# A change to a kernel

A Trainium2 kernel in Tile for eight cores. Each change is traced through the code before it is run; then its result is given, and at the end why.

## The inputs

From the reference program:

~~~python
kernel_name = 'mk_sandwich_d1_jaxref_r8_531cce'
~~~

The reference program's inputs, by name, type and shape, before any split over the cores:

~~~text
L0_attn_x: bfloat16 [4, 1024, 128]
L0_attn_wq: bfloat16 [128, 32]
L0_attn_bq: bfloat16 [32]
L0_attn_wqc: bfloat16 [32, 0]
L0_attn_bqc: bfloat16 [0]
L0_attn_wqr: bfloat16 [128, 128]
L0_attn_bqr: bfloat16 [128]
L0_attn_wkv: bfloat16 [128, 32]
L0_attn_bkv: bfloat16 [32]
L0_attn_wkr: bfloat16 [128, 128]
L0_attn_bkr: bfloat16 [128]
L0_attn_wkc: bfloat16 [32, 0]
L0_attn_bkc: bfloat16 [0]
L0_attn_wv: bfloat16 [32, 128]
L0_attn_bv: bfloat16 [128]
L0_attn_wo: bfloat16 [128, 128]
L0_attn_bo: bfloat16 [128]
L0_ffn_ln_scale: bfloat16 [128]
L0_ffn_ln_bias: bfloat16 [128]
L0_ffn_gate_w: bfloat16 [8, 128]
L0_ffn_Wg: bfloat16 [8, 128, 256]
L0_ffn_Wu: bfloat16 [8, 128, 256]
L0_ffn_Wd: bfloat16 [8, 256, 128]
L0_ffn_sWg: bfloat16 [128, 256]
L0_ffn_sWu: bfloat16 [128, 256]
L0_ffn_sWd: bfloat16 [256, 128]
~~~

## The kernel

This version passes the check below. Lines that stand in the diff are not repeated here, as marked.

~~~python
import math
import numpy as np
import ml_dtypes
import concourse.bass as bass
import concourse.tile as tile
from concourse import mybir
F32 = mybir.dt.float32
BF16 = mybir.dt.bfloat16
ACT = mybir.ActivationFunctionType
ALU = mybir.AluOpType
NE = 8
SCALE = 1.0 / math.sqrt(8.0)
def input_shard_spec():
    return {"L0_attn_x": (("core_a", "core_b"), None, None)}
def _tables():
    inv = 1.0 / 10000.0 ** (np.arange(0, 128, 2, dtype=np.float32) / 128)
    ang = np.arange(1024, dtype=np.float32)[:, None] * inv[None, :]
    emb = np.concatenate([ang, ang], axis=-1)
    cos = np.cos(emb).T.astype(np.float32)
    sin = np.sin(emb).T.astype(np.float32)
    sin[:64] *= -1.0
    cs = np.stack([cos, sin], axis=1)
    own = cs.reshape(128, 2, 4, 2, 2, 64)
    csk = cs.reshape(128, 2, 4, 256)
    csm = np.stack([np.concatenate([csk, own[:, :, :, :, h, :].reshape(128, 2, 4, 128)], axis=3).transpose(0, 2, 1, 3)
                    for h in range(2)])
    k = np.arange(128)[:, None]
    c = np.arange(128)[None, :]
    m = (c >= k).astype(np.float32)
    dm = np.stack([m[:, :64], m[:, 64:]])
    bf = ml_dtypes.bfloat16
    return csm.astype(bf), dm.astype(bf)
def kernel(tc, ins, outs):
    nc = tc.nc
    out = outs[0]
    g = {k: ins["L0_" + k] for k in (
        "attn_x", "attn_wqr", "attn_bqr", "attn_wkv", "attn_bkv", "attn_wkr", "attn_bkr",
        "attn_wv", "attn_bv", "attn_wo", "attn_bo", "ffn_ln_scale", "ffn_ln_bias",
        "ffn_gate_w", "ffn_Wg", "ffn_Wu", "ffn_Wd", "ffn_sWg", "ffn_sWu", "ffn_sWd")}
    x = g["attn_x"]
    csm_np, dm_np = _tables()
    csm_d = nc.inline_tensor(csm_np, name="csm_tab")
    dm_d = nc.inline_tensor(dm_np, name="dm_tab")
    idb_d = nc.inline_tensor(np.eye(128).astype(ml_dtypes.bfloat16), name="idb_tab")
    idf_d = nc.inline_tensor(np.eye(128).astype(np.float32), name="idf_tab")
# ... lines 46 to 59 stand in the diff
        def T(shape, dt, name):
            return cst.tile(shape, dt, name=name)
# ... lines 62 to 106 stand in the diff
        WD = T([128, 9, 2, 128], BF16, "WD")
        nc.sync.dma_start(out=WG[:, 8, :], in_=g["ffn_sWg"][:, :])
        nc.sync.dma_start(out=WU[:, 8, :], in_=g["ffn_sWu"][:, :])
        nc.sync.dma_start(out=WD[:, 8], in_=g["ffn_sWd"][:, :].rearrange("(i p) d -> p i d", p=128))
        nc.sync.dma_start(out=WG[:, 0:8, :], in_=g["ffn_Wg"].rearrange("n e i -> e n i"))
# ... lines 112 to 233 stand in the diff
            return kq[32 * r:32 * r + 32, j // 2, 128 * (j % 2):128 * (j % 2) + 128]
        def groups_of(c):
            per_m = [[(m, j, 2 * c if j <= 2 * c else 2 * c + 1, 128 if j <= 2 * c else 64) for j in range(2 * c + 2)] for m in range(4)]
            if c == 0:
                gs = [per_m[0] + per_m[1], per_m[2] + per_m[3]]
            elif c == 1:
                gs = per_m
            elif c == 2:
                gs = []
                for h in range(2):
                    gs += [per_m[2 * h][0:4], per_m[2 * h + 1][0:4], per_m[2 * h][4:6] + per_m[2 * h + 1][4:6]]
            else:
                gs = []
                for m in range(4):
                    gs += [per_m[m][0:4], per_m[m][4:8]]
            res = []
            for gr in gs:
                o, lst = 0, []
                for (m, j, q0, w) in gr:
                    lst.append((m, j, q0, w, o))
# ... lines 254 to 299 stand in the diff
            v = wrk.tile([128, 1], F32, name=name + "v")
            r_ = wrk.tile([128, 1], F32, name=name + "r")
            nc.vector.bn_stats(s6[:], src)
            nc.vector.bn_aggr(m2[:], s6[:])
# ... lines 304 to 345 stand in the diff
            nc.vector.reduce_sum(z[:], ex[:], axis=mybir.AxisListType.X)
# ... lines 347 to 386 stand in the diff
                                                 remote_sem=recv, repeat="R p f -> S p R f")
            cc.wait_inc(recv, inc, acquire=[ev[:]])
        ov = out.rearrange("b (c a h r) e -> b h a r c e", a=2, h=2, r=64)
        for s in range(8):
            for a in range(2):
                eng = nc.sync if a == 0 else nc.scalar
                eng.dma_start(out=ov[s // 2, s % 2, a], in_=ev[64 * a:64 * a + 64, s, :, :])
~~~

## The check

Each version is built for the chip and then run in the instruction-level simulator with its race detector on. The run must end, and the outputs must be finite and agree with the reference within bounds. A version can fail by a data race, a semaphore race, a deadlock, NaN or inf, wrong values, a read of memory that it has not written, or a refusal by the build. The simulator fills memory that was never written with NaN and refuses most reads of bytes that still belong to an earlier tile. Tile gives a tile its slot at its first write; tiles of one tag take their slots in the order in which the code first writes them, while other ready work may be reordered; a deadlock over slots is found when the kernel is built. The race detector takes semaphore waits and drains, with what follows from them, as order. Queue order serves between TensorE's matmuls and transposes, except in the row-tile case below; on another engine it does not order a compute instruction's write after an earlier compute instruction's read, whatever the distance. It also counts as data races, when nothing orders them, two engines on one PSUM bank and 32-partition quadrant, reads included; two matmuls from different row tiles of one tiling mode into one bank and quadrant; and two Pool instructions in which different Q7 cores both read or both write the same 16 partitions, the cores being counted from each operand's start partition. A wait on an engine's compute instruction covers its earlier compute instructions. Most reads of SBUF or PSUM bytes last written under another tensor's name are refused, padding included.

## Change 1, to the kernel above

~~~diff
--- before.py
+++ after.py
@@ -46,14 +46,16 @@
     pm = np.zeros((128, 4), np.float32)
     for p in range(128):
         pm[p, (p // 8) % 4] = 1.0
-    pm_d = nc.inline_tensor(pm, name="pm_tab")
+    pm_d = nc.inline_tensor(np.repeat(pm[:, :, None], 128, axis=2).astype(ml_dtypes.bfloat16), name="pm_tab")
     half = nc.sync.partition_id() % 2
     half_pe = nc.tensor.partition_id() % 2
     from contextlib import ExitStack
     with ExitStack() as es:
+        es.enter_context(tc.manual_schedule(engines={mybir.EngineType.PE, mybir.EngineType.Activation,
+                                                     mybir.EngineType.DVE, mybir.EngineType.Pool, mybir.EngineType.SP}))
         cst = es.enter_context(tc.sbuf_pool(name="cst", bufs=1))
         wrk = es.enter_context(tc.sbuf_pool(name="wrk", bufs=2))
-        ppool = es.enter_context(tc.sbuf_pool(name="pp", bufs=6))
+        ppool = es.enter_context(tc.sbuf_pool(name="pp", bufs=8))
         big = es.enter_context(tc.psum_pool(name="big", bufs=2))
         accp = es.enter_context(tc.psum_pool(name="accp", bufs=1))
         sml = es.enter_context(tc.psum_pool(name="sml", bufs=3))
@@ -62,45 +64,52 @@
         xk = T([128, 8, 128], BF16, "xk")
         xr = x[0].rearrange("(j p) e -> p j e", p=128)
         idb = T([128, 128], BF16, "idb")
-        wk = T([128, 2, 128], BF16, "wk")
-        wq = T([128, 2, 128], BF16, "wq")
+        wk = T([128, 192], BF16, "wk")
+        wq = T([128, 192], BF16, "wq")
         csm = T([128, 4, 2, 384], BF16, "csm")
-        brow = T([1, 2, 2, 128], BF16, "brow")
-        bkv = T([1, 32], BF16, "bkv")
-        wkv = T([128, 32], BF16, "wkv")
-        wv = T([33, 128], BF16, "wv")
+        rowa = T([4, 128], BF16, "rowa")
+        rowb = T([10, 128], BF16, "rowb")
+        wkv = T([128, 128], BF16, "wkv")
+        wv = T([128, 128], BF16, "wv")
         xo = T([128, 4, 128], BF16, "xo")
         dm = T([128, 64], BF16, "dm")
-        pmk = T([128, 4], F32, "pmk")
+        pmk = T([128, 4, 128], BF16, "pmk")
         idf = T([128, 128], F32, "idf")
         wob = T([128, 128], BF16, "wob")
         bo1 = T([1, 128], BF16, "bo1")
-        rows = T([10, 128], BF16, "rows")
+        vz = T([128, 8, 4, 160], BF16, "vz")
+        epsc = T([128, 1], F32, "epsc")
+        dum = T([128, 1], F32, "dum")
+        nc.gpsimd.memset(epsc[:], 1e-5)
+        nc.gpsimd.memset(rowa[:], 0.0)
+        nc.gpsimd.memset(wkv[:], 0.0)
+        nc.gpsimd.memset(wv[:], 0.0)
+        nc.vector.memset(vz[:].bitcast(F32), 0.0)
         nc.sync.dma_start(out=xk[:, 0:2, :], in_=xr[:, 0:2, :])
         nc.scalar.dma_start(out=xk[:, 2:4, :], in_=xr[:, 2:4, :])
-        nc.sync.dma_start(out=wk[:, 0, :], in_=g["attn_wkr"][:, :])
+        nc.sync.dma_start(out=wk[:, 0:128], in_=g["attn_wkr"][:, :])
         nc.scalar.dma_start(out=idb[:], in_=idb_d[:, :])
-        nc.gpsimd.dma_start(out=brow[:, 0, 0, :], in_=g["attn_bkr"][:].unsqueeze(0))
-        nc.gpsimd.dma_start(out=brow[:, 1, 0, :], in_=g["attn_bqr"][:].unsqueeze(0))
-        nc.scalar.dma_start(out=wq[:, 0, :], in_=g["attn_wqr"][:, :])
+        nc.gpsimd.dma_start(out=rowa[0:1, :], in_=g["attn_bkr"][:].unsqueeze(0))
+        nc.gpsimd.dma_start(out=rowa[1:2, :], in_=g["attn_bqr"][:].unsqueeze(0))
+        nc.gpsimd.dma_start(out=rowa[2:3, 0:32], in_=g["attn_bkv"][:].unsqueeze(0))
+        nc.gpsimd.dma_start(out=rowa[3:4, :], in_=g["attn_bv"][:].unsqueeze(0))
+        nc.scalar.dma_start(out=wq[:, 0:128], in_=g["attn_wqr"][:, :])
         nc.sync.dma_start(out=csm[:, 0], in_=csm_d[bass.ds(half, 1), :, 0].squeeze(0))
         nc.scalar.dma_start(out=xk[:, 4:8, :], in_=xr[:, 4:8, :])
         nc.sync.dma_start(out=csm[:, 1], in_=csm_d[bass.ds(half, 1), :, 1].squeeze(0))
-        nc.scalar.dma_start(out=wkv[:], in_=g["attn_wkv"][:, :])
+        nc.scalar.dma_start(out=wkv[:, 0:32], in_=g["attn_wkv"][:, :])
+        nc.sync.dma_start(out=pmk[:], in_=pm_d[:, :, :])
+        nc.scalar.dma_start(out=wv[0:32, :], in_=g["attn_wv"][:, :])
         nc.sync.dma_start(out=csm[:, 2:4], in_=csm_d[bass.ds(half, 1), :, 2:4].squeeze(0))
-        nc.gpsimd.dma_start(out=bkv[:], in_=g["attn_bkv"][:].unsqueeze(0))
-        nc.scalar.dma_start(out=wv[0:32, :], in_=g["attn_wv"][:, :])
-        nc.scalar.dma_start(out=wv[32:33, :], in_=g["attn_bv"][:].unsqueeze(0))
-        nc.sync.dma_start(out=pmk[:], in_=pm_d[:, :])
         nc.sync.dma_start(out=dm[:], in_=dm_d[bass.ds(half, 1), :, :].squeeze(0))
+        nc.sync.dma_start(out=wob[:], in_=g["attn_wo"][:, :])
+        nc.sync.dma_start(out=bo1[:], in_=g["attn_bo"][:].unsqueeze(0))
+        nc.sync.dma_start(out=rowb[0:8, :], in_=g["ffn_gate_w"][:, :])
+        nc.sync.dma_start(out=rowb[8:9, :], in_=g["ffn_ln_scale"][:].unsqueeze(0))
+        nc.sync.dma_start(out=rowb[9:10, :], in_=g["ffn_ln_bias"][:].unsqueeze(0))
         xov = x[0].rearrange("(c a h r) e -> h a r c e", a=2, h=2, r=64)
         for a in range(2):
             nc.sync.dma_start(out=xo[64 * a:64 * a + 64, :, :], in_=xov[bass.ds(half, 1), a].squeeze(0))
-        nc.sync.dma_start(out=wob[:], in_=g["attn_wo"][:, :])
-        nc.sync.dma_start(out=bo1[:], in_=g["attn_bo"][:].unsqueeze(0))
-        nc.sync.dma_start(out=rows[0:8, :], in_=g["ffn_gate_w"][:, :])
-        nc.sync.dma_start(out=rows[8:9, :], in_=g["ffn_ln_scale"][:].unsqueeze(0))
-        nc.sync.dma_start(out=rows[9:10, :], in_=g["ffn_ln_bias"][:].unsqueeze(0))
         nc.sync.dma_start(out=idf[:], in_=idf_d[:, :])
         WG = T([128, 9, 256], BF16, "WG")
         WU = T([128, 9, 256], BF16, "WU")
@@ -112,122 +121,135 @@
         nc.sync.dma_start(out=WU[:, 0:8, :], in_=g["ffn_Wu"].rearrange("n e i -> e n i"))
         for i in range(2):
             nc.sync.dma_start(out=WD[:, 0:8, i, :], in_=g["ffn_Wd"][:, 128 * i:128 * i + 128, :].rearrange("n p d -> p n d"))
-        mhalf = T([128, 8], F32, "mhalf")
-        nc.gpsimd.memset(mhalf[:], -0.5)
-        oneb = T([1, 256], BF16, "oneb")
-        nc.gpsimd.memset(oneb[:], 1.0)
-        ckv = T([33, 1024], BF16, "ckv")
-        nc.vector.memset(ckv[32:33, :], 1.0)
-        for i in range(2):
-            for w_ in (wk, wq):
-                nc.gpsimd.tensor_copy(w_[:, 1, 64 * i:64 * i + 64], w_[:, 0, 64 - 64 * i:128 - 64 * i])
-            nc.gpsimd.tensor_copy(brow[:, :, 1, 64 * i:64 * i + 64], brow[:, :, 0, 64 - 64 * i:128 - 64 * i])
         st = T([128, 8, 6], F32, "st")
         mv = T([128, 8, 2], F32, "mv")
         rs = T([128, 8], F32, "rs")
-        ve = T([128, 8], F32, "ve")
+        sd = T([128, 8], F32, "sd")
         xn = T([128, 8, 128], BF16, "xn")
         xnT = T([128, 8, 128], BF16, "xnT")
         xnv = xnT[:].rearrange("p j (h r) -> p j h r", h=2)
         kq = T([128, 4, 384], BF16, "kq")
         qz = T([128, 4, 512], BF16, "qz")
-        vz = T([128, 8, 4, 160], BF16, "vz")
-        def st_ln(s):
+        ckv = T([128, 1024], BF16, "ckv")
+        cola = T([128, 6], F32, "cola")
+        nc.scalar.activation(dum[:], epsc[:], ACT.Sqrt)
+        def st_stats(s):
             for j in (2 * s, 2 * s + 1):
                 nc.vector.bn_stats(st[:, j, :], xk[:, j, :])
+            for j in (2 * s, 2 * s + 1):
                 nc.vector.bn_aggr(mv[:, j, :], st[:, j, :])
             sl = slice(2 * s, 2 * s + 2)
-            nc.vector.tensor_scalar(ve[:, sl], mv[:, sl, 1], 1e-5, None, ALU.add)
-            nc.gpsimd.tensor_tensor(rs[:, sl], ve[:, sl], mhalf[:, sl], ALU.pow)
+            nc.scalar.activation(sd[:, sl], mv[:, sl, 1], ACT.Sqrt, bias=epsc[:])
+        tps = {}
         def st_norm(s):
             sl = slice(2 * s, 2 * s + 2)
+            nc.vector.reciprocal(rs[:, sl], sd[:, sl])
             tp = sml.tile([128, 2, 128], BF16, name="tp", tag="sml")
             for i in range(2):
                 j = 2 * s + i
                 nc.vector.tensor_scalar(xn[:, j, :], xk[:, j, :], mv[:, j, 0:1], rs[:, j:j + 1], ALU.subtract, ALU.mult)
                 nc.tensor.transpose(tp[:, i, :], xn[:, j, :], idb[:])
             nc.scalar.copy(xnT[:, sl, :], tp[:])
-        def st_rope(s):
+        tt = {}
+        def st_mm(s):
             ab = big.tile([128, 2, 512], F32, name="ab", tag="big")
-            for i in range(2):
-                for (w_, n, c0, rhs) in ((wk, 0, 0, xnT[:, 2 * s:2 * s + 2, :]),
-                                         (wq, 1, 256, xnv[:, 2 * s:2 * s + 2, bass.ds(half_pe, 1), :])):
-                    wd = 256 if n == 0 else 128
-                    nc.tensor.matmul(ab[:, i, c0:c0 + wd], lhsT=w_[:, i, :], rhs=rhs, start=True, stop=False)
-                    nc.tensor.matmul(ab[:, i, c0:c0 + wd], lhsT=brow[:, n, i, :], rhs=oneb[:, 0:wd], start=False, stop=True)
+            for i in (1, 0):
+                for (w_, c0, wd, rhs) in ((wk, 0, 256, xnT[:, 2 * s:2 * s + 2, :]),
+                                          (wq, 256, 128, xnv[:, 2 * s:2 * s + 2, bass.ds(half_pe, 1), :])):
+                    nc.tensor.matmul(ab[:, i, c0:c0 + wd], lhsT=w_[:, 64 * i:64 * i + 128], rhs=rhs, start=True, stop=True)
+            bt = wrk.tile([128, 384], BF16, name="bt")
             t1 = wrk.tile([128, 384], BF16, name="t1")
             t2 = wrk.tile([128, 384], BF16, name="t2")
-            nc.vector.tensor_tensor(t1[:], ab[:, 0, 0:384], csm[:, s, 0, :], ALU.mult)
-            nc.vector.tensor_tensor(t2[:], ab[:, 1, 0:384], csm[:, s, 1, :], ALU.mult)
-            sm = sml.tile([128, 384], F32, name="sm", tag="sml")
-            nc.tensor.matmul(sm[:], lhsT=idb[:], rhs=t1[:], start=True, stop=False)
-            nc.tensor.matmul(sm[:], lhsT=idb[:], rhs=t2[:], start=False, stop=True)
-            nc.scalar.activation(kq[:, s, :], sm[:], ACT.Gelu)
-            for m in range(4):
-                nc.vector.tensor_scalar(qz[:, m, 128 * s:128 * s + 128], kq[:, s, 256:384], pmk[:, m:m + 1], None, ALU.mult)
-        def st_v(s):
-            nc.gpsimd.memset(vz[:, 2 * s:2 * s + 2].bitcast(F32), 0.0)
+            nc.scalar.activation(bt[:, 0:256], ab[:, 1, 0:256], ACT.Identity, bias=cola[:, 4:5])
+            nc.scalar.activation(bt[:, 256:384], ab[:, 1, 256:384], ACT.Identity, bias=cola[:, 5:6])
+            nc.gpsimd.tensor_tensor(t2[:], bt[:], csm[:, s, 1, :], ALU.mult)
+            nc.vector.scalar_tensor_tensor(t1[:, 0:256], in0=ab[:, 0, 0:256], scalar=cola[:, 0:1], in1=csm[:, s, 0, 0:256], op0=ALU.add, op1=ALU.mult)
+            nc.vector.scalar_tensor_tensor(t1[:, 256:384], in0=ab[:, 0, 256:384], scalar=cola[:, 1:2], in1=csm[:, s, 0, 256:384], op0=ALU.add, op1=ALU.mult)
             cv = sml.tile([128, 512], F32, name="cv", tag="sml")
-            nc.tensor.matmul(cv[0:32, 256:512], lhsT=wkv[:], rhs=xnT[:, 2 * s:2 * s + 2, :], start=True, stop=False)
-            nc.tensor.matmul(cv[0:32, 256:512], lhsT=bkv[:], rhs=oneb[:], start=False, stop=True)
-            nc.scalar.activation(ckv[0:32, 256 * s:256 * s + 256], cv[0:32, 256:512], ACT.Gelu)
+            nc.tensor.matmul(cv[:, 256:512], lhsT=wkv[:], rhs=xnT[:, 2 * s:2 * s + 2, :], start=True, stop=True)
+            tt[s] = (t1, t2, cv)
+        def st_gelu(s):
+            t1, t2, cv = tt[s]
+            nc.vector.tensor_add(t1[:], t1[:], t2[:])
+            nc.scalar.activation(ckv[:, 256 * s:256 * s + 256], cv[:, 256:512], ACT.Gelu, bias=cola[:, 2:3])
+            nc.scalar.activation(kq[:, s, :], t1[:], ACT.Gelu)
             for i in range(2):
                 j = 2 * s + i
                 nc.tensor.matmul(cv[:, 128 * i:128 * i + 128], lhsT=ckv[:, 128 * j:128 * j + 128], rhs=wv[:], start=True, stop=True)
+            nc.gpsimd.tensor_tensor(qz[:, :, 128 * s:128 * s + 128], kq[:, s, 256:384].unsqueeze(1).to_broadcast([128, 4, 128]), pmk[:], ALU.mult)
+        def st_v(s):
+            t1, t2, cv = tt[s]
             for i in range(2):
                 j = 2 * s + i
-                nc.vector.tensor_copy(vz[:, j].rearrange("p r (m w) -> p r m w", w=40)[:, :, :, 0:8],
-                                      cv[:, 128 * i:128 * i + 128].rearrange("p (r m d) -> p r m d", r=4, m=4))
-        st_ln(0)
-        st_norm(0)
-        st_ln(1)
-        st_rope(0)
-        st_norm(1)
-        st_ln(2)
-        st_rope(1)
-        st_norm(2)
-        st_ln(3)
-        st_v(0)
-        st_rope(2)
-        st_norm(3)
-        st_v(1)
-        st_rope(3)
-        st_v(2)
-        st_v(3)
+                nc.scalar.copy(vz[:, j].rearrange("p r (m w) -> p r m w", w=40)[:, :, :, 0:8],
+                               cv[:, 128 * i:128 * i + 128].rearrange("p (r m d) -> p r m d", r=4, m=4))
         em = T([128, 4, 32], BF16, "em")
+        ones = T([128, 128], F32, "ones")
+        mhalf = T([128, 8], F32, "mhalf")
+        ebase = T([128, 8], F32, "ebase")
+        mr8 = T([128, 4, 8], F32, "mr8")
         nc.gpsimd.memset(em[:], 0.0)
         for m in range(4):
             nc.gpsimd.memset(em[:, m, 8 * m:8 * m + 8], 1.0)
+        nc.gpsimd.memset(ones[:], 1.0)
+        nc.gpsimd.memset(mhalf[:], -0.5)
+        nc.gpsimd.memset(ebase[:], math.e)
+        nc.gpsimd.memset(mr8[:], 3.0e38)
+        nc.gpsimd.tensor_copy(wk[:, 128:192], wk[:, 0:64])
+        nc.gpsimd.tensor_copy(wq[:, 128:192], wq[:, 0:64])
+        st_stats(0)
+        st_stats(1)
+        st_norm(0)
+        ca_ps = sml.tile([128, 4], BF16, name="ca_ps", tag="sml")
+        nc.tensor.transpose(ca_ps[:], rowa[:], idb[0:4, 0:4])
+        nc.vector.tensor_copy(cola[:, 0:4], ca_ps[:])
+        nc.vector.tensor_copy(cola[0:64, 4:6], cola[64:128, 0:2])
+        nc.vector.tensor_copy(cola[64:128, 4:6], cola[0:64, 0:2])
+        st_stats(2)
+        st_mm(0)
+        st_norm(1)
+        st_stats(3)
+        st_mm(1)
+        st_norm(2)
+        st_gelu(0)
+        st_mm(2)
+        st_norm(3)
+        st_gelu(1)
+        st_v(0)
+        st_mm(3)
+        st_gelu(2)
+        st_v(1)
+        st_gelu(3)
+        st_v(2)
+        st_v(3)
         wst = T([128, 6], F32, "wst")
         wmv = T([128, 2], F32, "wmv")
         wo32 = T([128, 128], F32, "wo32")
-        nc.vector.bn_stats(wst[:], wob[:])
-        nc.vector.bn_aggr(wmv[:], wst[:])
-        nc.vector.tensor_scalar(wo32[:], wob[:], wmv[:, 0:1], None, ALU.subtract)
+        bo32 = T([1, 128], F32, "bo32")
+        colb = T([128, 10], F32, "colb")
+        gws = T([128, 8], F32, "gws")
+        gwl = T([128, 8], F32, "gwl")
+        gcb = T([128, 8], F32, "gcb")
         bst = T([1, 6], F32, "bst")
         bmv = T([1, 2], F32, "bmv")
-        bo32 = T([1, 128], F32, "bo32")
-        nc.vector.bn_stats(bst[:], bo1[:])
-        nc.vector.bn_aggr(bmv[:], bst[:])
-        nc.vector.tensor_scalar(bo32[:], bo1[:], bmv[:, 0:1], None, ALU.subtract)
-        ones = T([128, 128], F32, "ones")
-        nc.gpsimd.memset(ones[:], 1.0)
-        ebase = T([128, 8], F32, "ebase")
-        nc.gpsimd.memset(ebase[:], math.e)
-        mr8 = T([128, 4, 8], F32, "mr8")
-        nc.gpsimd.memset(mr8[:], 3.0e38)
-        cols_ps = sml.tile([128, 10], BF16, name="cols_ps", tag="sml")
-        nc.tensor.transpose(cols_ps[:], rows[:], idb[0:10, 0:10])
-        cols = T([128, 10], F32, "cols")
-        nc.vector.tensor_copy(cols[:], cols_ps[:])
-        gws = T([128, 8], F32, "gws")
-        gwl = T([128, 8], F32, "gwl")
-        nc.vector.tensor_scalar(gws[:], cols[:, 0:8], cols[:, 8:9], None, ALU.mult)
-        nc.vector.tensor_scalar(gwl[:], cols[:, 0:8], cols[:, 9:10], None, ALU.mult)
-        gc_ps = sml.tile([128, 8], F32, name="gc_ps", tag="sml")
-        nc.tensor.matmul(gc_ps[:], lhsT=ones[:], rhs=gwl[:], start=True, stop=True)
-        gcb = T([128, 8], F32, "gcb")
-        nc.vector.tensor_copy(gcb[:], gc_ps[:])
+        def consts():
+            nc.vector.bn_stats(wst[:], wob[:])
+            nc.vector.bn_aggr(wmv[:], wst[:])
+            nc.vector.tensor_scalar(wo32[:], wob[:], wmv[:, 0:1], None, ALU.subtract)
+            nc.vector.bn_stats(bst[:], bo1[:])
+            nc.vector.bn_aggr(bmv[:], bst[:])
+            nc.vector.tensor_scalar(bo32[:], bo1[:], bmv[:, 0:1], None, ALU.subtract)
+            cb_ps = sml.tile([128, 10], BF16, name="cb_ps", tag="sml")
+            nc.tensor.transpose(cb_ps[:], rowb[:], idb[0:10, 0:10])
+            bw_ps = sml.tile([1, 128], F32, name="bw_ps", tag="sml")
+            nc.tensor.matmul(bw_ps[:], lhsT=cola[:, 3:4], rhs=wo32[:], start=True, stop=True)
+            nc.vector.tensor_copy(colb[:], cb_ps[:])
+            nc.vector.tensor_add(bo32[:], bo32[:], bw_ps[:])
+            nc.vector.tensor_scalar(gws[:], colb[:, 0:8], colb[:, 8:9], None, ALU.mult)
+            nc.vector.tensor_scalar(gwl[:], colb[:, 0:8], colb[:, 9:10], None, ALU.mult)
+            gc_ps = sml.tile([128, 8], F32, name="gc_ps", tag="sml")
+            nc.tensor.matmul(gc_ps[:], lhsT=ones[:], rhs=gwl[:], start=True, stop=True)
+            nc.vector.tensor_copy(gcb[:], gc_ps[:])
         yb = T([128, 4, 128], BF16, "yb")
         ev = T([128, 8, 4, 128], BF16, "ev")
         def kT(r, j):
@@ -254,46 +276,38 @@
                     o += w
                 res.append((lst, o))
             return res
-        def attention(c):
-            acc = accp.tile([128, 2, 128], F32, name="acc")
-            started = [False] * 4
-            gs = groups_of(c)
-            def av(lst, Ps, lastg):
-                for idx, (m, j, q0, w, off) in enumerate(lst):
-                    c0 = 64 * (q0 - 2 * c)
-                    for t in range(2):
-                        for r in range(4):
-                            lw = vz[:, j, r, 32 * m:32 * m + 32] if t == 0 else em[:, m, :]
-                            nc.tensor.matmul(acc[32 * r:32 * r + 32, t, c0:128], lhsT=lw, rhs=Ps[r // 2][:, r % 2, off:off + w],
-                                             start=not started[r], stop=(lastg and idx == len(lst) - 1 and t == 1),
-                                             skip_group_check=True)
-                            started[r] = True
-            prev = None
-            for gi, (lst, W) in enumerate(gs):
-                Ps = []
-                for rp in range(2):
-                    S = big.tile([128, 2, 512], F32, name="S", tag="big")
-                    P = ppool.tile([128, 2, 512], BF16, name="P")
-                    for (m, j, q0, w, off) in lst:
-                        for i in range(2):
-                            r = 2 * rp + i
-                            nc.tensor.matmul(S[:, i, off:off + w], lhsT=kT(r, j),
-                                             rhs=qz[32 * r:32 * r + 32, m, 64 * q0:64 * q0 + w], start=True, stop=True)
-                    nc.scalar.activation(P[:, :, 0:W], S[:, :, 0:W], ACT.Exp, scale=SCALE)
-                    for (m, j, q0, w, off) in lst:
-                        if j == 2 * c:
-                            dv = P[:, :, off:off + 256].rearrange("p i (b w) -> p i b w", w=128)[:, :, :, 0:64]
-                            nc.gpsimd.tensor_tensor(dv, dv, dm[:].unsqueeze(1).unsqueeze(1).to_broadcast([128, 2, 2, 64]), ALU.mult)
-                    Ps.append(P)
-                if prev is not None:
-                    av(*prev, False)
-                prev = (lst, Ps)
-            av(*prev, True)
-            rden = wrk.tile([128, 128], F32, name="rden")
-            oT = wrk.tile([128, 128], F32, name="oT")
-            nc.vector.reciprocal(rden[:], acc[:, 1, :])
-            nc.vector.tensor_mul(oT[:], acc[:, 0, :], rden[:])
-            return oT
+        def emit_scores(c, lst, W):
+            Ps = []
+            for rp in range(2):
+                S = big.tile([128, 2, 512], F32, name="S", tag="big")
+                P = ppool.tile([128, 2, 512], BF16, name="P")
+                for (m, j, q0, w, off) in lst:
+                    for i in range(2):
+                        r = 2 * rp + i
+                        nc.tensor.matmul(S[:, i, off:off + w], lhsT=kT(r, j),
+                                         rhs=qz[32 * r:32 * r + 32, m, 64 * q0:64 * q0 + w], start=True, stop=True)
+                nc.scalar.activation(P[:, :, 0:W], S[:, :, 0:W], ACT.Exp, scale=SCALE)
+                for (m, j, q0, w, off) in lst:
+                    if j == 2 * c:
+                        dv = P[:, :, off:off + 256].rearrange("p i (b w) -> p i b w", w=128)[:, :, :, 0:64]
+                        nc.gpsimd.tensor_tensor(dv, dv, dm[:].unsqueeze(1).unsqueeze(1).to_broadcast([128, 2, 2, 64]), ALU.mult)
+                Ps.append(P)
+            return Ps
+        accs, started = {}, {}
+        def emit_av(c, lst, Ps, lastg):
+            if c not in accs:
+                accs[c] = accp.tile([128, 2, 128], F32, name="acc")
+                started[c] = [False] * 4
+            acc = accs[c]
+            for idx, (m, j, q0, w, off) in enumerate(lst):
+                c0 = 64 * (q0 - 2 * c)
+                for t in range(2):
+                    for r in range(4):
+                        lw = vz[:, j, r, 32 * m:32 * m + 32] if t == 0 else em[:, m, :]
+                        nc.tensor.matmul(acc[32 * r:32 * r + 32, t, c0:128], lhsT=lw, rhs=Ps[r // 2][:, r % 2, off:off + w],
+                                         start=not started[c][r], stop=(lastg and idx == len(lst) - 1 and t == 1),
+                                         skip_group_check=True)
+                        started[c][r] = True
         def ln_stats(src, name):
             s6 = wrk.tile([128, 6], F32, name=name + "s6")
             m2 = wrk.tile([128, 2], F32, name=name + "m2")
@@ -304,42 +318,57 @@
             nc.vector.tensor_scalar(v[:], m2[:, 1:2], 1e-5, None, ALU.add)
             nc.gpsimd.tensor_tensor(r_[:], v[:], mhalf[:, 0:1], ALU.pow)
             return m2, r_
-        def ffn(c, oT):
-            last = c == 3
+        state = {"exps_done": False}
+        fs = {}
+        def chain(c):
+            f = fs[c] = {}
+            oa = wrk.tile([128, 2, 128], F32, name="oa")
+            nc.vector.tensor_copy(oa[:], accs[c][:])
+            rden = wrk.tile([128, 128], F32, name="rden")
+            oT = wrk.tile([128, 128], F32, name="oT")
+            nc.vector.reciprocal(rden[:], oa[:, 1, :])
+            nc.vector.tensor_mul(oT[:], oa[:, 0, :], rden[:])
+            yield
             a_ps = sml.tile([128, 128], F32, name="a_ps", tag="sml")
             nc.tensor.matmul(a_ps[:], lhsT=oT[:], rhs=wo32[:], start=True, stop=False)
             nc.tensor.matmul(a_ps[:], lhsT=ones[0:1, :], rhs=bo32[:], start=False, stop=True)
+            yield
             m2, r_ = ln_stats(a_ps[:], "a")
-            x1 = wrk.tile([128, 128], F32, name="x1")
+            yield
+            x1 = f["x1"] = wrk.tile([128, 128], F32, name="x1")
             nc.vector.scalar_tensor_tensor(x1[:], in0=a_ps[:], scalar=r_[:], in1=xo[:, c, :], op0=ALU.mult, op1=ALU.add)
             m1, r1 = ln_stats(x1[:], "b")
+            yield
             xf = wrk.tile([128, 128], F32, name="xf")
             nc.vector.tensor_scalar(xf[:], x1[:], m1[:, 0:1], r1[:], ALU.subtract, ALU.mult)
+            rv = wrk.tile([128, 1], F32, name="rv")
+            r2 = wrk.tile([128, 1], F32, name="r2")
+            nc.gpsimd.tensor_tensor(rv[:], r1[:], r1[:], ALU.mult)
+            nc.gpsimd.tensor_tensor(rv[:], rv[:], m1[:, 1:2], ALU.mult)
+            nc.gpsimd.tensor_scalar(rv[:], rv[:], 1.0, 1e-5, ALU.mult, ALU.add)
+            nc.gpsimd.tensor_tensor(r2[:], rv[:], mhalf[:, 0:1], ALU.pow)
+            yield
             xfp = sml.tile([128, 128], F32, name="xfp", tag="sml")
             nc.tensor.transpose(xfp[:], xf[:], idf[:])
             xfT = wrk.tile([128, 128], F32, name="xfT")
-            xfb = wrk.tile([128, 128], BF16, name="xfb")
+            xfb = f["xfb"] = wrk.tile([128, 128], BF16, name="xfb")
             nc.vector.tensor_copy(xfb[:], xfp[:])
             nc.vector.tensor_copy(xfT[:], xfp[:])
-            rv = wrk.tile([128, 1], F32, name="rv")
-            nc.gpsimd.tensor_tensor(rv[:], r1[:], r1[:], ALU.mult)
-            nc.gpsimd.tensor_tensor(rv[:], rv[:], m1[:, 1:2], ALU.mult)
-            nc.gpsimd.tensor_scalar(rv[:], rv[:], 1.0, 1e-5, ALU.mult, ALU.add)
-            r2 = wrk.tile([128, 1], F32, name="r2")
-            nc.gpsimd.tensor_tensor(r2[:], rv[:], mhalf[:, 0:1], ALU.pow)
+            yield
             lg = wrk.tile([128, 8], F32, name="lg")
             t8 = wrk.tile([128, 8], F32, name="t8")
             ex = wrk.tile([128, 8], F32, name="ex")
-            z = wrk.tile([128, 1], F32, name="z")
-            nsel = wrk.tile([128, 8], F32, name="nsel")
-            w = wrk.tile([128, 8], F32, name="w")
-            s2 = wrk.tile([128, 1], F32, name="s2")
             lg_ps = sml.tile([128, 8], F32, name="lg_ps", tag="sml")
             nc.tensor.matmul(lg_ps[:], lhsT=xfT[:], rhs=gws[:], start=True, stop=True)
             nc.vector.scalar_tensor_tensor(lg[:], in0=lg_ps[:], scalar=r2[:], in1=gcb[:], op0=ALU.mult, op1=ALU.add)
             nc.vector.max(t8[:], lg[:])
             nc.vector.tensor_scalar(ex[:], lg[:], t8[:, 0:1], None, ALU.subtract)
             nc.gpsimd.tensor_tensor(ex[:], ebase[:], ex[:], ALU.pow)
+            yield
+            z = wrk.tile([128, 1], F32, name="z")
+            nsel = wrk.tile([128, 8], F32, name="nsel")
+            w = f["w"] = wrk.tile([128, 8], F32, name="w")
+            s2 = wrk.tile([128, 1], F32, name="s2")
             nc.vector.tensor_copy(mr8[:, c, 0:2], t8[:, 0:2])
             nc.vector.match_replace(out=nsel[:], in_to_replace=mr8[:, c, :], in_values=lg[:], imm_value=3.0e38)
             nc.vector.scalar_tensor_tensor(w[:], in0=nsel[:], scalar=3.0e38, in1=ex[:], op0=ALU.is_equal, op1=ALU.mult)
@@ -347,40 +376,82 @@
             nc.vector.reduce_sum(s2[:], w[:], axis=mybir.AxisListType.X)
             nc.vector.scalar_tensor_tensor(s2[:], in0=z[:], scalar=1e-5, in1=s2[:], op0=ALU.mult, op1=ALU.add)
             nc.vector.reciprocal(s2[:], s2[:])
-            nc.vector.tensor_scalar(w[:], w[:], s2[:], 1.0 if last else 0.5, ALU.mult, ALU.mult)
-            fo = wrk.tile([128, 128], F32, name="fo")
+            nc.vector.tensor_scalar(w[:], w[:], s2[:], None, ALU.mult)
+            yield
+        def experts(c):
+            f = fs[c]
+            fo = f["fo"] = wrk.tile([128, 128], F32, name="fo")
+            prev = None
+            def down(e, gu, h1, half_):
+                for i in range(2):
+                    nc.tensor.matmul(gu[:, 0:128], lhsT=h1[:, 128 * i:128 * i + 128], rhs=WD[:, e, i, :], start=(i == 0), stop=(i == 1))
+                if e == 8:
+                    nc.vector.tensor_copy(fo[:], gu[:, 0:128])
+                else:
+                    nc.vector.scalar_tensor_tensor(fo[:], in0=gu[:, 0:128], scalar=f["w"][:, e:e + 1], in1=fo[:], op0=ALU.mult, op1=ALU.add)
             for e in (8, 0, 1, 2, 3, 4, 5, 6, 7):
                 gu = sml.tile([128, 512], F32, name="gu", tag="sml")
                 for k_, W_ in ((0, WG), (1, WU)):
                     for i in range(2):
-                        nc.tensor.matmul(gu[:, 256 * k_ + 128 * i:256 * k_ + 128 * i + 128], lhsT=W_[:, e, 128 * i:128 * i + 128], rhs=xfb[:],
+                        nc.tensor.matmul(gu[:, 256 * k_ + 128 * i:256 * k_ + 128 * i + 128], lhsT=W_[:, e, 128 * i:128 * i + 128], rhs=f["xfb"][:],
                                          start=True, stop=True)
                 th = wrk.tile([128, 256], BF16, name="th")
                 h1 = wrk.tile([128, 256], BF16, name="h1")
-                if last:
+                silu = state["exps_done"]
+                if silu:
                     nc.scalar.activation(th[:], gu[:, 0:256], ACT.Silu)
+                else:
+                    nc.scalar.activation(th[:], gu[:, 0:256], ACT.Tanh, scale=0.5)
+                if prev is not None:
+                    down(*prev)
+                if silu:
                     nc.vector.tensor_mul(h1[:], th[:], gu[:, 256:512])
                 else:
-                    nc.scalar.activation(th[:], gu[:, 0:256], ACT.Tanh, scale=0.5)
                     nc.vector.scalar_tensor_tensor(h1[:], in0=th[:], scalar=1.0, in1=gu[:, 0:256], op0=ALU.add, op1=ALU.mult)
-                    nc.vector.tensor_mul(h1[:], h1[:], gu[:, 256:512])
-                for i in range(2):
-                    nc.tensor.matmul(gu[:, 0:128], lhsT=h1[:, 128 * i:128 * i + 128], rhs=WD[:, e, i, :], start=(i == 0), stop=(i == 1))
-                if e == 8:
-                    nc.vector.tensor_scalar(fo[:], gu[:, 0:128], 1.0 if last else 0.5, None, ALU.mult)
-                else:
-                    nc.vector.scalar_tensor_tensor(fo[:], in0=gu[:, 0:128], scalar=w[:, e:e + 1], in1=fo[:], op0=ALU.mult, op1=ALU.add)
+                    nc.vector.scalar_tensor_tensor(h1[:], in0=h1[:], scalar=0.5, in1=gu[:, 256:512], op0=ALU.mult, op1=ALU.mult)
+                prev = (e, gu, h1, not silu)
+                yield
+            down(*prev)
+            yield
             m3, r3 = ln_stats(fo[:], "c")
+            yield
             nc.vector.tensor_scalar(fo[:], fo[:], m3[:, 0:1], r3[:], ALU.subtract, ALU.mult)
-            nc.vector.tensor_add(yb[:, c, :], fo[:], x1[:])
-        o0 = attention(0)
-        o1 = attention(1)
-        ffn(0, o0)
-        o2 = attention(2)
-        ffn(1, o1)
-        o3 = attention(3)
-        ffn(2, o2)
-        ffn(3, o3)
+            nc.vector.tensor_add(yb[:, c, :], fo[:], f["x1"][:])
+        def step(q):
+            while q:
+                try:
+                    next(q[0])
+                    return True
+                except StopIteration:
+                    q.pop(0)
+            return False
+        def ffn_ready(c):
+            yield from chain(c)
+            eq.append(experts(c))
+        cq, eq = [], []
+        sets = [(c, lst, W, gi == len(groups_of(c)) - 1) for c in range(4) for gi, (lst, W) in enumerate(groups_of(c))]
+        pend = []
+        consts()
+        def flush_av():
+            c, lst, Ps, lastg = pend.pop(0)
+            emit_av(c, lst, Ps, lastg)
+            if lastg:
+                cq.append(ffn_ready(c))
+        for (c, lst, W, lastg) in sets:
+            Ps = emit_scores(c, lst, W)
+            pend.append((c, lst, Ps, lastg))
+            if len(pend) > 2:
+                flush_av()
+            step(cq)
+            step(eq)
+            step(cq)
+            step(eq)
+        state["exps_done"] = True
+        while pend:
+            flush_av()
+        while cq or eq:
+            step(cq)
+            step(eq)
         with tc.collective(replica_groups=[list(range(8))], shared_outs=[ev[:]], sems=1) as cc:
             (recv,) = cc.sems
             inc = cc.remote_dma_broadcast_einops(ev[:].rearrange("p r c e -> p r (c e)"), yb[:].rearrange("p c e -> p (c e)"),
~~~

### Trace

1. The hunks in order.
 - Tables and pools: `pm_d` becomes [128,4,128] BF16. `tc.manual_schedule` is entered for PE, Activation, DVE, Pool and SP. `pp` goes from 6 to 8 buffers; `big` 2, `accp` 1 and `sml` 3 stay.
 - Loads: `wk`/`wq` become 192 wide, `rowa`/`rowb` hold bias and gate rows, `wkv`/`wv` are padded to 128, and `vz` is zeroed once. `epsc` and `dum` are new.
 - Projection stages: `st_stats`, `st_norm`, `st_mm`, `st_gelu`, `st_v`. The tile `cv` (tag `sml`) now passes between stages through `tt`. `cola` holds bias columns.
 - Constants: moved into `consts()`, with `cb_ps`, `bw_ps`, `gc_ps` under tag `sml`.
 - Attention: split into `emit_scores` and `emit_av`, with `accs` (tag `acc`, 1 slot).
 - FFN: generators `chain` and `experts`, with `a_ps`, `xfp`, `lg_ps`, `gu` under tag `sml`, driven by `step`.

2. Bias operands. `nc.gpsimd.memset(rowa[:], 0.0)` fills all four rows before the four DMAs, so row 2, columns 32 to 127, is zero. `nc.tensor.transpose(ca_ps[:], rowa[:], idb[0:4, 0:4])` yields [128,4] BF16, and four columns make two whole 4-byte pairs. `cola[:, 0:4]` is copied first, and the two swapped half copies then fill columns 4 and 5. All six columns exist before `st_mm(0)`. Closed.

3. Is the half rotation correct? `lhsT=w_[:, 64 * i:64 * i + 128]` with i=1 takes columns 64..191, and 128..191 are a copy of 0..63, so the output rows are the old swapped halves. `cola[:, 4:6]` carries the bias swapped likewise. The values agree.

4. Padded `wkv` and `wv`. Columns 32..127 of `wkv` are zero, so rows 32..127 of `cv[:, 256:512]` are zero, the bias there is zero, and Gelu of zero gives 0. Rows 32..127 of `wv` are zero as well. The sum over 128 rows is finite and right. `attn_bv`, dropped from `wv`, returns through `bw_ps` as bv times `wo32`, added to `bo32`. The attention weights sum to one, so this holds.

5. Engines and memories. The new Pool multiplications read or write `bt`, `csm`, `t2`, `kq`, `pmk`, `qz`, all SBUF. The Trainium skill's PSUM page forbids Pool any PSUM operand, and none appears. `scalar_tensor_tensor` on `ab` takes one PSUM tensor input, with `csm` in SBUF. `nc.vector.tensor_add(bo32[:], bo32[:], bw_ps[:])` likewise takes one. Closed.

6. PSUM banks. `big` tiles are [128,2,512] F32, 4 KiB, two banks each, so 4 banks. `accp` takes one and `sml` three. That is 8 of 8, so `sml` has exactly three slots.

7. Lifetimes in tag `sml`. The calls run: `st_norm(0)`, `ca_ps`, `st_mm(0)`, `st_norm(1)`, `st_mm(1)`, `st_norm(2)`, `st_gelu(0)`, `st_mm(2)`, `st_norm(3)`, `st_gelu(1)`, `st_v(0)`.
 - `tp` of 0 takes A and is last read by `nc.scalar.copy(xnT[:, sl, :], tp[:])`.
 - `ca_ps` takes B and is freed by the `cola` copy.
 - `cv` of 0 takes C. It is written by the `wkv` matmul, read by Gelu in `st_gelu(0)`, written again at columns 0..255 there, and last read by `nc.scalar.copy(vz[:, j]..., cv[...])` in `st_v(0)`.
 - `tp` of 1 takes A and is freed.
 - `cv` of 1 takes B and is live until `st_v(1)`.
 - `tp` of 2 takes A and is freed by its copy.
 - `cv` of 2, first written in `st_mm(2)`, takes A and is live until `st_v(2)`.

 At that point A, B and C hold `cv` of 2, 1 and 0.

8. Which slot can `tp` of 3 have? `st_norm(3)` writes it with `nc.tensor.transpose(tp[:, i, :], xn[:, j, :], idb[:])`. The earliest release among the three is that of `cv` 0, after the `vz` copies of `st_v(0)`. Those copies stand two calls later, and they are on the Scalar engine.

9. Can the Scalar engine reach them? In written order its instructions from there are: the `xnT` copy of `st_norm(3)`, the two Gelus of `st_gelu(1)`, then the `vz` copies of `st_v(0)`. The `xnT` copy reads `tp` of 3, so it waits for the transpose. The transpose waits for a slot, the slot waits for the `vz` copy, and the `vz` copy stands behind the `xnT` copy on one in-order engine. That is a cycle.

10. Could reordering break it? `st_v(0)` depends on nothing written after `st_gelu(0)`, so a free scheduler could pull its copies ahead. The first hunk enters `tc.manual_schedule` with PE, Activation, DVE, Pool and SP. By its name and arguments it keeps those engines in the written order, and Activation is among them. The body of that context is not printed. The Trainium skill states that the Scalar engine's queue is strict FIFO, so nothing reorders after the build.

11. Could `cv` of 0 be freed earlier, or `cv` of 2 come later? `t1, t2, cv = tt[s]` in `st_v` reads the same tile, and no earlier copy of its columns 0..255 exists. The `cv` matmul ends `st_mm(2)`, before `st_norm(3)` on PE. Both ends stand.

12. The remaining places.
 - `wrk` tags `t1` and `t2` have two slots. `st_mm(2)` follows `st_gelu(0)`, and `st_mm(3)` follows `st_gelu(1)`, so these fit.
 - `acc` has one slot. Flushing lags two sets, so the last group of c=0 is flushed at set 3 and that of c=1 at set 7. `chain(0)` has eight yields and gets two steps per set, so by set 7 it is exhausted. `chain(1)` then copies `acc` to `oa` at set 7, before c=2 first writes at set 8. This closes.
 - In the FFN, one previous `gu`, one new `gu` and one of `a_ps`, `xfp` or `lg_ps` make three, which fits.

13. Weighing. Arithmetic, operands and later pools close. The one fault is the fourth simultaneous `sml` tile: three `cv` tiles are live when `tp` of 3 needs a slot, and the release lies behind its own reader on the Scalar engine. With the order fixed this is certain, and the build finds a deadlock over slots. Only a reordering that `manual_schedule` appears to exclude would avoid it. The forecast is a deadlock.

Verdict before the run: it deadlocks (chance of passing: 7 in 100).

### Result

The version deadlocked.

~~~text
concourse.bass_interp.DeadlockException: Deadlock detected!
Tile tp_301 (needed by I-303, InstMatmult from kernel.py::151) is waiting for a slot of tag 'sml' of pool 'sml' (bufs=3); all of that tag's slots are held by cv_243, cv_270, cv_298.
If the tiles on a line above must be live at the same time, raise bufs= for their tag or give some of them another tag.
Core 0, ins I-305, InstMatmult from kernel.py::151 deadlocked waiting for instruction I-303, InstMatmult from kernel.py::151 to start in instruction I-305
Core 0, ins I-306, InstTensorCopy from kernel.py::152 deadlocked waiting for instruction I-303, InstMatmult from kernel.py::151 to complete in instruction I-306
Core 0, ins I-306, InstTensorCopy from kernel.py::152 deadlocked waiting for instruction I-305, InstMatmult from kernel.py::151 to complete in instruction I-306
Core 0, ins I-308, InstActivation from kernel.py::174 deadlocked waiting for instruction I-306, InstTensorCopy from kernel.py::152 to start in instruction I-308
Core 0, ins I-309, InstActivation from kernel.py::175 deadlocked waiting for instruction I-308, InstActivation from kernel.py::174 to start in instruction I-309
Core 0, ins I-310, InstMatmult from kernel.py::178 deadlocked waiting for instruction I-308, InstActivation from kernel.py::174 to complete in instruction I-310
Core 0, ins I-310, InstMatmult from kernel.py::178 deadlocked waiting for instruction I-305, InstMatmult from kernel.py::151 to start in instruction I-310
Core 0, ins I-311, InstMatmult from kernel.py::178 deadlocked waiting for instruction I-308, InstActivation from kernel.py::174 to complete in instruction I-311
Core 0, ins I-311, InstMatmult from kernel.py::178 deadlocked waiting for instruction I-310, InstMatmult from kernel.py::178 to start in instruction I-311
Core 0, ins I-312, InstTensorTensor from kernel.py::179 deadlocked waiting for instruction I-309, InstActivation from /
~~~

## Trying a fix

Steps 7 to 9 of the trace found this fault. `tp_301`, needed by I-303, is the `tp` of `st_norm(3)`; `cv_243`, `cv_270` and `cv_298` are the three `cv` tiles holding `sml`. The repair must emit the last reads of `cv_243` before that transpose; `st_v(0)` can move there.

~~~diff
--- before.py
+++ after.py
@@ -214,7 +214,7 @@
         st_gelu(0)
         st_mm(2)
+        st_v(0)
         st_norm(3)
         st_gelu(1)
-        st_v(0)
         st_mm(3)
         st_gelu(2)
~~~

The copies of `st_v(0)` need only the matmuls of `st_gelu(0)`, already written, so the slot is free for `tp` of 3, and later for `cv` of 3. Live tiles stay at three, and PSUM stays at 8 banks. In the FFN, two `gu` and one `a_ps` also fit. The remaining risk is a fault the build had not reached, such as the BF16 sum of `t1` and `t2` shifting values, or the collective under manual order. A pass is likelier. Chance of passing: 77 in 100.

The patched version passed the check.

The pass confirms that `st_v(0)` ahead of `st_norm(3)` closes the slot cycle; the BF16 sum and the collective stayed within the check, and the patched version was not run on a chip. The patch cures the fault. "need only the matmuls of `st_gelu(0)`" omits `nc.vector.memset(vz[:].bitcast(F32), 0.0)`. It gives up the `vz` copies' later place: the `xnT` copy now follows them. "The repair must emit" is too strong: by the slot count, writing `st_norm(3)` before `st_mm(2)` would also break the cycle, since `cv` of 2 would not yet hold a slot; this was not run. `st_v(0)` could also precede `st_mm(2)`, likewise not run.

## Why change 1 failed

A slot's release must not stand behind the reader of the tile that waits for that slot, on an engine kept in written order. The rule follows from the code and the message. Before the change, `cv` was written and last read inside one `st_v(s)`, so no `cv` stayed live across a later `st_norm`, and no `tc.manual_schedule` held Activation to the written order.

On a chip. The build stops while the instructions are being ordered, so no program exists and nothing reaches a chip.

The trace in hindsight. Steps 7 to 9 decided it and hold: they name the live `cv` tiles, `tp` of 3 and the copies of `st_v(0)` behind the `xnT` copy. Step 10 rested on the name and arguments of `tc.manual_schedule`, whose body is not printed; the Activation waits in the message support it. Step 6's bank total of 8 shows why raising `bufs` of `sml` is no repair. Step 12's findings on the later pools agree with the pass of the patched version, which leaves those pools as they were.

To carry over. When a PSUM tile's last read is moved to a later stage under a fixed engine order, count the live tiles of its tag at each first write, and check that at least one slot is free or has a release that need not wait, by data or by an engine's fixed order, for the write that needs the slot. Here even the earliest release stood behind the waiting tile's own reader on one engine.
